# A change to a kernel

A Trainium2 kernel in Tile for eight cores. Each change is traced through the code before it is run; then its result is given, and at the end why.

## The reference

~~~python
import numpy as np
import jax
import jax.numpy as jnp
def _softmax(x, axis=-1):
    return jax.nn.softmax(x, axis=axis)
def _gelu(x):
    return jax.nn.gelu(x, approximate=True)
def _silu(x):
    return jax.nn.silu(x)
def _sigmoid(x):
    return jax.nn.sigmoid(x)
def _layernorm(x, axis=-1, eps=1e-5):
    m = jnp.mean(x, axis=axis, keepdims=True)
    v = jnp.var(x, axis=axis, keepdims=True)
    return (x - m) / jnp.sqrt(v + eps)
def _scatter_add(tgt, idx, src, axis=0):
    return tgt.at[idx].add(src)
def _segment_sum(src, seg, n):
    return jax.ops.segment_sum(src, seg, n)
kernel_name = 'mk_conv_preact_d2_conv_nchw192_8196a7'
def setup_float32(seed: int = 0):
    np.random.seed(seed)
    _w = jnp.asarray
    def _rec_inputs():
        import jax
        import jax.numpy as jnp
        _gk = jax.random.key(0)
        x = -0.0001836 + 1 * jax.random.normal(jax.random.fold_in(_gk, 1), (4, 192, 256, 256), jnp.float32)
        return x
    x = _rec_inputs()
    def _L0_conv_setup():
        import jax, jax.numpy as jnp
        import numpy as np
        P = 8
        DIM = 192
        key = jax.random.key(0)
        k1, k2 = jax.random.split(key)
        x = jax.random.normal(k1, (8, DIM, 256, 256), dtype=jnp.float32)
        w_proj = jax.random.normal(k2, (DIM, DIM), dtype=jnp.float32) * 0.05
        fft_filter = jnp.ones((DIM, 1, 1, P, P // 2 + 1), dtype=jnp.float32)
        return {'x': x, 'w_proj': w_proj, 'fft_filter': fft_filter}
    _L0_conv_all = _L0_conv_setup()
    _L0_conv_in = {k: v for k, v in _L0_conv_all.items() if k in ('w_proj', 'fft_filter', )}
    del _L0_conv_all
    def _L1_conv_setup():
        import jax, jax.numpy as jnp
        import numpy as np
        P = 8
        DIM = 192
        key = jax.random.key(0)
        k1, k2 = jax.random.split(key)
        x = jax.random.normal(k1, (8, DIM, 256, 256), dtype=jnp.float32)
        w_proj = jax.random.normal(k2, (DIM, DIM), dtype=jnp.float32) * 0.05
        fft_filter = jnp.ones((DIM, 1, 1, P, P // 2 + 1), dtype=jnp.float32)
        return {'x': x, 'w_proj': w_proj, 'fft_filter': fft_filter}
    _L1_conv_all = _L1_conv_setup()
    _L1_conv_in = {k: v for k, v in _L1_conv_all.items() if k in ('w_proj', 'fft_filter', )}
    del _L1_conv_all
    return {
        "x": x,
        "L0_conv_w_proj": _L0_conv_in["w_proj"],
        "L0_conv_fft_filter": _L0_conv_in["fft_filter"],
        "L1_conv_w_proj": _L1_conv_in["w_proj"],
        "L1_conv_fft_filter": _L1_conv_in["fft_filter"],
    }
def reference_float32(x, L0_conv_w_proj, L0_conv_fft_filter, L1_conv_w_proj, L1_conv_fft_filter):
    import jax
    import jax.numpy as jnp
    def _L0_conv_ref(x, w_proj, fft_filter):
        import jax, jax.numpy as jnp
        import numpy as np
        P = 8
        DIM = 192
        y = jnp.einsum('oc,bchw->bohw', w_proj, x)
        b, c, h, w = y.shape
        h_n = (P - h % P) % P
        w_n = (P - w % P) % P
        y = jnp.pad(y, ((0, 0), (0, 0), (0, h_n), (0, w_n)), mode='reflect')
        H, W = (y.shape[2], y.shape[3])
        yp = y.reshape(b, c, H // P, P, W // P, P).transpose(0, 1, 2, 4, 3, 5)
        f = jnp.fft.rfft2(yp.astype(jnp.float32))
        f = f * fft_filter
        yp = jnp.fft.irfft2(f, s=(P, P))
        y = yp.transpose(0, 1, 2, 4, 3, 5).reshape(b, c, H, W)
        return y[:, :, :h, :w]
    def _L1_conv_ref(x, w_proj, fft_filter):
        import jax, jax.numpy as jnp
        import numpy as np
        P = 8
        DIM = 192
        y = jnp.einsum('oc,bchw->bohw', w_proj, x)
        b, c, h, w = y.shape
        h_n = (P - h % P) % P
        w_n = (P - w % P) % P
        y = jnp.pad(y, ((0, 0), (0, 0), (0, h_n), (0, w_n)), mode='reflect')
        H, W = (y.shape[2], y.shape[3])
        yp = y.reshape(b, c, H // P, P, W // P, P).transpose(0, 1, 2, 4, 3, 5)
        f = jnp.fft.rfft2(yp.astype(jnp.float32))
        f = f * fft_filter
        yp = jnp.fft.irfft2(f, s=(P, P))
        y = yp.transpose(0, 1, 2, 4, 3, 5).reshape(b, c, H, W)
        return y[:, :, :h, :w]
    def _gn(v, G=32, eps=1e-5):
        B_, C_, H_, W_ = v.shape
        g = v.reshape(B_, G, C_ // G, H_, W_)
        m = jnp.mean(g, axis=(2, 3, 4), keepdims=True)
        s = jnp.var(g, axis=(2, 3, 4), keepdims=True)
        return ((g - m) / jnp.sqrt(s + eps)).reshape(v.shape)
    def _ln_c(v, eps=1e-6):
        m = jnp.mean(v, axis=1, keepdims=True)
        s = jnp.var(v, axis=1, keepdims=True)
        return (v - m) / jnp.sqrt(s + eps)
    def _ln_t(v, eps=1e-5):
        m = jnp.mean(v, axis=-1, keepdims=True)
        s = jnp.var(v, axis=-1, keepdims=True)
        return (v - m) / jnp.sqrt(s + eps)
    def _to_tokens(v):
        B_, C_, H_, W_ = v.shape
        return v.reshape(B_, C_, H_ * W_).transpose(0, 2, 1)
    def _from_tokens(t, like):
        B_, C_, H_, W_ = like.shape
        return t.transpose(0, 2, 1).reshape(B_, C_, H_, W_)
    x = x + _L0_conv_ref(_gn(x), L0_conv_w_proj, L0_conv_fft_filter)
    x = x + _L1_conv_ref(_gn(x), L1_conv_w_proj, L1_conv_fft_filter)
    return x
_drawn_inputs = setup_float32
def setup_float32(seed=0):
    import zlib
    import numpy as np
    out = dict(_drawn_inputs(seed))
    spreads = {'L0_conv_fft_filter': (1.0, 0.2), 'L1_conv_fft_filter': (1.0, 0.2)}
    factors = {}
    for name, (base, spread) in spreads.items():
        noise = np.random.default_rng([zlib.crc32(name.encode()), seed]).standard_normal(out[name].shape)
        drawn = base * np.exp(spread * noise) if base else spread * noise
        out[name] = jnp.asarray(drawn.astype(out[name].dtype))
    for name, factor in factors.items():
        out[name] = (out[name] * factor).astype(out[name].dtype)
    return out
def setup_inputs():
    return {k: jnp.asarray(v).astype(jnp.bfloat16) for k, v in setup_float32(0).items()}
def reference(**inputs):
    out = reference_float32(**{k: v.astype(jnp.float32) for k, v in inputs.items()})
    return jax.tree.map(lambda v: v.astype(jnp.bfloat16), out)
~~~

## The kernel

This version passes the check below.

~~~python
import math
import ml_dtypes
import numpy as np
import concourse.bass as bass
from concourse import mybir
from concourse.libnrt import (
    PhysicalAddress,
    get_dma_mask_from_physical,
    logical_to_physical_core_id,
)
BF = mybir.dt.bfloat16
F32 = mybir.dt.float32
ALU = mybir.AluOpType
AF = mybir.ActivationFunctionType
GROUPS = [list(range(8))]
NB, C, H, W = 4, 192, 256, 256
HC = H // 8
NPX = HC * W
NSLOT = 4
PIECE = 256
EPS = 1e-5
IN_FLIGHT = 1 << 20
def input_shard_spec():
    return {"x": (None, None, ("core_a", "core_b", "hbm"), None)}
def _constants():
    i, j = np.meshgrid(np.arange(8), np.arange(8), indexing="ij")
    def gain(u, v):
        e = np.zeros(40)
        if v in (0, 4):
            e[u * 5 + v] += 0.5
            e[((-u) % 8) * 5 + v] += 0.5
        elif v < 4:
            e[u * 5 + v] = 1.0
        else:
            e[((-u) % 8) * 5 + 8 - v] = 1.0
        return e
    rows, norm, sel, seen = [], [], [], set()
    for u in range(8):
        for v in range(8):
            if (u, v) in seen:
                continue
            m = ((-u) % 8, (-v) % 8)
            seen |= {(u, v), m}
            ph = 2 * np.pi * ((u * i + v * j) % 8) / 8
            fs = [(np.cos(ph), 1 / 64)] if m == (u, v) else [(np.cos(ph), 2 / 64), (np.sin(ph), 2 / 64)]
            for a, n in fs:
                rows.append(np.where(np.abs(a) < 1e-9, 0.0, a).ravel())
                norm.append(n)
                sel.append(gain(u, v))
    basis, norm, sel = np.array(rows), np.array(norm), np.array(sel).T
    fwd = np.zeros((128, 128))
    inv = np.zeros((128, 128))
    sel2 = np.zeros((128, 128))
    for pt in range(2):
        px = (np.arange(8)[:, None] * 16 + pt * 8 + np.arange(8)[None, :]).ravel()
        fr = pt * 64 + np.arange(64)
        fwd[np.ix_(px, fr)] = basis.T
        inv[np.ix_(fr, px)] = basis * norm[:, None]
        sel2[:40, fr] = sel
    ident = np.eye(128)
    glo = np.zeros((128, 128))
    ghi = np.zeros((128, 128))
    glo[np.arange(128), np.arange(128) // 6] = 1
    chi = 128 + np.arange(128) % 64
    ghi[np.arange(128), chi // 6] = 1
    cb = np.concatenate([fwd, inv, sel2, ident, glo, ghi], axis=1).astype(ml_dtypes.bfloat16)
    glot = np.zeros((128, 128))
    ghit = np.zeros((128, 128))
    glot[:32] = glo[:, :32].T
    ghit[:32] = ghi[:, :32].T
    n = 6.0 * H * W
    ones = np.zeros((128, 2))
    ones[:, 0], ones[:, 1] = 1 / n, -1 / n
    cf = np.concatenate([glo[:, :32], ghi[:, :32], glot, ghit, np.eye(128)[:, :32], ones], axis=1).astype(np.float32)
    return cb, cf
def kernel(tc, ins, outs):
    nc = tc.nc
    x, out = ins["x"], outs[0]
    pid = nc.sync.partition_id()
    cb_np, cf_np = _constants()
    cb_d = nc.inline_tensor(cb_np, name="const_bf")
    cf_d = nc.inline_tensor(cf_np, name="const_f32")
    with (
        tc.sbuf_pool(name="keep", bufs=1) as keep,
        tc.sbuf_pool(name="work", bufs=3) as work,
        tc.tile_pool(name="ps", bufs=2, space=bass.MemoryType.PSUM) as ps,
    ):
        every = [keep.tile([8, 64], F32, name=f"every{n}") for n in range(2 * NB)]
        xlo = [keep.tile([128, NPX], BF, name=f"xlo{b}") for b in range(NB)]
        xhi = [keep.tile([128, NPX // 2], BF, name=f"xhi{b}") for b in range(NB)]
        rlo = [keep.tile([128, 7, 2, PIECE], BF, name=f"rlo{s}") for s in range(NSLOT)]
        rhi = [keep.tile([128, 7, PIECE], BF, name=f"rhi{s}") for s in range(NSLOT)]
        with tc.collective(replica_groups=GROUPS, sems=2 * NB + NSLOT + 1, kept=NSLOT,
                           shared_outs=[t[:] for t in every + rlo + rhi]) as cc:
          with tc.manual_schedule(engines={mybir.EngineType.PE, mybir.EngineType.Activation, mybir.EngineType.DVE,
                                           mybir.EngineType.Pool, mybir.EngineType.SP}):
            run(tc, cc, x, out, ins, pid, cb_d, cf_d, keep, work, ps, xlo, xhi, rlo, rhi, every)
def run(tc, cc, x, out, ins, pid, cb_d, cf_d, keep, work, ps, xlo, xhi, rlo, rhi, every_all):
        nc = tc.nc
        def load(b, eng):
            for k in range(2):
                ks = slice(2048 * k, 2048 * k + 2048)
                src = x[b, 0:128].rearrange("c h w -> c (h w)").rearrange("c (s r) -> c s r", s=2)[:, :, ks]
                eng.dma_start(out=xlo[b][:].rearrange("c (s r) -> c s r", s=2)[:, :, ks], in_=src)
                for s in range(2):
                    eng.dma_start(out=xhi[b][64 * s:64 * s + 64, ks],
                                  in_=x[b, 128:192].rearrange("c h w -> c (h w)")[:, 4096 * s + 2048 * k:4096 * s + 2048 * k + 2048])
        cb = keep.tile([128, 768], BF, name="cb")
        cf = keep.tile([128, 354], F32, name="cf")
        nc.scalar.dma_start(out=cb[:], in_=cb_d[:, :])
        nc.scalar.dma_start(out=cf[:], in_=cf_d[:, :])
        load(0, nc.sync)
        fwd, inv, sel, ident, glob, ghib = (cb[:, 128 * n:128 * (n + 1)] for n in range(6))
        glo, ghi = cf[:, 0:32], cf[:, 32:64]
        glot, ghit, i32 = cf[0:32, 64:192], cf[0:32, 192:320], cf[0:32, 320:352]
        pinv, ninv = cf[0:8, 352:353], cf[0:8, 353:354]
        wt, dmul, ddc = [], [], []
        raws, fls, fhs = [], [], []
        def load_weights(layer, eng):
            wp, ff = ins[f"L{layer}_conv_w_proj"], ins[f"L{layer}_conv_fft_filter"]
            raw = keep.tile([128, 512], BF, name=f"raw{layer}")
            fl = keep.tile([128, 40], BF, name=f"fl{layer}")
            fh = keep.tile([128, 40], BF, name=f"fh{layer}")
            f2 = ff.rearrange("o a b u v -> o (a b u v)")
            eng.dma_start(out=raw[:, 0:192], in_=wp[0:128, :])
            eng.dma_start(out=raw[0:64, 256:448], in_=wp[128:192, :])
            eng.dma_start(out=fl[:], in_=f2[0:128, :])
            eng.dma_start(out=fh[0:64], in_=f2[128:192, :])
            eng.dma_start(out=fh[64:128], in_=f2[128:192, :])
            raws.append(raw)
            fls.append(fl)
            fhs.append(fh)
        def weight_parts(layer):
            raw, fl, fh = raws[layer], fls[layer], fhs[layer]
            wnl, wnh = raw[:, 0:256], raw[0:64, 256:512]
            t3 = keep.tile([128, 3, 256], BF, name=f"wt{layer}")
            ft = keep.tile([40, 192], BF, name=f"ft{layer}")
            d2 = keep.tile([128, 384], F32, name=f"d2{layer}")
            dd = keep.tile([128, 2], F32, name=f"ddc{layer}")
            wt.append(t3)
            dmul.append(d2)
            ddc.append(dd)
            nc.gpsimd.memset(t3[:, 1:3, :], 0.0)
            nc.gpsimd.tensor_copy(wnl[:, 192:256], wnl[:, 128:192])
            nc.gpsimd.tensor_copy(wnh[:, 192:256], wnh[:, 128:192])
            def project(n):
                p = ps.tile([128, 512], F32, name="m", tag="m", bufs=1)
                wc = slice(128 * n, 128 * n + 128)
                nc.tensor.matmul(p[:, 64:192], lhsT=wnl[:, wc], rhs=ident, start=True, stop=True)
                nc.tensor.matmul(p[:, 0:64], lhsT=wnh[:, wc], rhs=ident[0:64, 0:64], start=True, stop=True)
                nc.tensor.matmul(p[:, 192:256], lhsT=wnh[:, wc], rhs=ident[0:64, 0:64], start=True, stop=True)
                if n == 0:
                    nc.scalar.copy(t3[:, 0, :], p[:, 0:256])
                else:
                    nc.scalar.copy(t3[0:64, 1, :], p[0:64, 0:256])
                    nc.scalar.copy(t3[64:128, 2, :], p[64:128, 0:256])
            def filters():
                p = ps.tile([128, 512], F32, name="m", tag="m", bufs=1)
                nc.tensor.matmul(p[0:40, 0:128], lhsT=fl[:], rhs=ident, start=True, stop=True)
                nc.tensor.matmul(p[0:40, 128:192], lhsT=fh[0:64], rhs=ident[0:64, 0:64], start=True, stop=True)
                nc.scalar.copy(ft[:], p[0:40, 0:192])
            def gains():
                p = ps.tile([128, 512], F32, name="m", tag="m", bufs=1)
                nc.tensor.matmul(p[:, 0:192], lhsT=sel[0:40, :], rhs=ft[:], start=True, stop=True)
                nc.scalar.copy(d2[:, 0:192], p[:, 0:192])
                nc.scalar.copy(d2[:, 192:256], p[:, 128:192])
                nc.scalar.copy(d2[:, 256:384], p[:, 0:128])
                nc.vector.tensor_scalar_mul(dd[:, 0:1], fl[:, 0:1], -1.0)
                nc.vector.tensor_scalar_mul(dd[:, 1:2], fh[:, 0:1], -1.0)
            return [lambda: project(0), lambda: project(1), filters, gains]
        load_weights(0, nc.scalar)
        load_weights(1, nc.sync)
        epst = keep.tile([32, 2], F32, name="epst")
        nc.vector.memset(epst[:], EPS)
        nc.scalar.activation(epst[:, 1:2], epst[:, 0:1], AF.Sqrt)
        def send_row(layer, b, row_ps):
            row = work.tile([1, 64], F32, name="row", tag="row", bufs=2)
            nc.vector.tensor_copy(row[:], row_ps[0:1, 0:64])
            every, recv = every_all[2 * b + layer], cc.sems[2 * b + layer]
            inc = cc.remote_dma_broadcast_einops(every[:], row[:], remote_sem=recv, repeat="R p f -> S (R p) f")
            cc.wait_inc(recv, inc, acquire=[every[:]])
        def scale_weights(layer, b):
            every = every_all[2 * b + layer]
            p = ps.tile([128, 512], F32, name="m", tag="m", bufs=1)
            nc.tensor.matmul(p[0:32, 0:1], lhsT=every[:, 0:32], rhs=pinv, start=True, stop=True)
            nc.tensor.matmul(p[0:32, 1:2], lhsT=every[:, 32:64], rhs=pinv, start=True, stop=True)
            nc.tensor.matmul(p[0:32, 2:3], lhsT=every[:, 0:32], rhs=ninv, start=True, stop=True)
            st = work.tile([32, 8], F32, name="st", tag="st", bufs=2)
            nc.vector.tensor_copy(st[:, 1:4], p[0:32, 0:3])
            nc.vector.scalar_tensor_tensor(out=st[:, 4:5], in0=st[:, 1:2], scalar=st[:, 3:4], in1=st[:, 2:3], op0=ALU.mult, op1=ALU.add)
            nc.vector.tensor_scalar_max(st[:, 4:5], st[:, 4:5], 0.0)
            yield
            nc.scalar.activation(st[:, 5:6], st[:, 4:5], AF.Sqrt, bias=epst[:, 0:1])
            yield
            nc.vector.reciprocal(st[:, 0:1], st[:, 5:6])
            yield
            p2 = ps.tile([128, 512], F32, name="m", tag="m", bufs=1)
            nc.tensor.matmul(p2[:, 0:2], lhsT=glot, rhs=st[:, 0:2], start=True, stop=True)
            nc.tensor.matmul(p2[:, 2:4], lhsT=ghit, rhs=st[:, 0:2], start=True, stop=True)
            yield
            rc = work.tile([128, 4], F32, name="rc", tag="rc", bufs=2)
            nc.vector.tensor_copy(rc[:], p2[:, 0:4])
            t3 = wt[layer]
            we = work.tile([128, 3, 256], BF, name="we", tag="we", bufs=2)
            nc.vector.tensor_scalar_mul(we[:, 0, :], t3[:, 0, :], rc[:, 0:1])
            nc.vector.tensor_scalar_mul(we[:, 1:3, :], t3[:, 1:3, :], rc[:, 2:3])
            bias = work.tile([128, 2], F32, name="bias", tag="bias", bufs=3)
            mh = work.tile([128, 2, 2], BF, name="mh", tag="mh", bufs=2)
            held = []
            def split_mean():
                for n in range(2):
                    m = rc[:, 2 * n + 1:2 * n + 2]
                    nc.vector.tensor_copy(mh[:, n, 0:1], m)
                    nc.vector.tensor_sub(mh[:, n, 1:2], m, mh[:, n, 0:1])
            def project_mean():
                p3 = ps.tile([128, 512], F32, name="m", tag="m", bufs=1)
                held.append(p3)
                for part, cols, fcol in ((slice(0, 128), slice(64, 192), 0), (slice(0, 64), slice(0, 64), 2), (slice(64, 128), slice(0, 64), 2)):
                    nc.tensor.matmul(p3[part, fcol:fcol + 2], lhsT=we[:, 0, cols], rhs=mh[:, 0, :], start=True, stop=False)
                    nc.tensor.matmul(p3[part, fcol:fcol + 2], lhsT=we[:, 1, cols], rhs=mh[:, 1, :], start=False, stop=True)
            def finish_bias():
                p3 = held[0]
                nc.vector.reduce_sum(bias[:], p3[:, 0:4].rearrange("p (a b) -> p a b", b=2), axis=mybir.AxisListType.X)
                nc.vector.tensor_mul(bias[:], bias[:], ddc[layer][:])
            yield we, bias, {1: [split_mean], 3: [project_mean], 5: [finish_bias]}
        def load_rest():
            every = every_all[0]
            for n in range(1, NB):
                nc.gpsimd.tensor_copy(xlo[n][0:8, :].rearrange("c (k r) -> c k r", k=4)[:, 0:2, 0:1], every[:, 0:2].rearrange("c (k r) -> c k r", r=1))
                for part in (0, 64):
                    nc.gpsimd.tensor_copy(xhi[n][part:part + 8, :].rearrange("c (k r) -> c k r", k=2)[:, :, 0:1], every[:, 0:2].rearrange("c (k r) -> c k r", r=1))
                load(n, nc.sync)
        def square(src, acc, eng, junk=None):
            if junk is None:
                junk = work.tile([128, 1024], BF, name="junk" + eng, tag="junk" + eng, bufs=1)[:, 0:src.shape[1]]
            if eng == "act":
                nc.scalar.activation(junk, src, AF.Square, accum_out=acc)
            else:
                nc.vector.scalar_tensor_tensor(out=junk, in0=src, scalar=1.0, in1=src, op0=ALU.mult, op1=ALU.mult, accum_out=acc)
        def group_rows(s1, s2, nlo, more):
            cols = work.tile([128, 4], F32, name="cols4", tag="cols4", bufs=2)
            for n, (t, m) in enumerate(((s1, nlo[0]), (s2, nlo[1]))):
                nc.vector.reduce_sum(cols[:, 2 * n:2 * n + 1], t[:, 0:m], axis=mybir.AxisListType.X)
                nc.vector.reduce_sum(cols[:, 2 * n + 1:2 * n + 2], t[:, m:], axis=mybir.AxisListType.X)
            row_ps = ps.tile([128, 512], F32, name="m", tag="m", bufs=1)
            for n in range(2):
                nc.tensor.matmul(row_ps[0:1, 32 * n:32 * n + 32], lhsT=cols[:, 2 * n:2 * n + 1], rhs=glo, start=True, stop=False)
                nc.tensor.matmul(row_ps[0:1, 32 * n:32 * n + 32], lhsT=cols[:, 2 * n + 1:2 * n + 2], rhs=ghi, start=False, stop=n == 0)
            nc.tensor.matmul(row_ps[0:1, 32:64], lhsT=more[:], rhs=i32, start=False, stop=True)
            return row_ps
        def natural(b, which, k):
            return xlo[b][:, 2048 * (2 * which + k):2048 * (2 * which + k) + 2048] if which < 2 else xhi[b][:, 2048 * k:2048 * k + 2048]
        def new_tiles():
            return work.tile([128, 3, 16, 8, 16], BF, name="xt", tag="xt", bufs=3)
        def relayout(b, k, which, eng):
            eng.tensor_copy(halves[b][k][:, which].rearrange("c t i w -> c i t w"), natural(b, which, k).rearrange("c (i t w) -> c i t w", i=8, t=16))
        def put_back(b, k, which, eng):
            eng.tensor_copy(natural(b, which, k).rearrange("c (i t w) -> c i t w", i=8, t=16), halves[b][k][:, which].rearrange("c t i w -> c i t w"))
        class LaterStats:
            def __init__(self, b):
                self.b = b
                self.s2 = work.tile([128, 9], F32, name="sq", tag="sq", bufs=2)
                self.sh = work.tile([128, 4], F32, name="sh", tag="sh", bufs=2)
                self.s12 = work.tile([32, 2], F32, name="sx", tag="sx", bufs=2)
                self.cols = work.tile([128, 3], F32, name="cols2", tag="cols2", bufs=2)
                self.scratch = scratch[b - 1]
                self.acc = None
                def parts(f, n):
                    return [lambda m=m: f(m) for m in range(n)]
                self.lows, self.highs = parts(self.low_sum, 32), parts(self.high_sum, 4)
                self.pool, self.pooled, self.squares = parts(self.pool_square, 3), parts(self.pooled_sum, 12), parts(self.act_square, 9)
            def source(self, n):
                return natural(self.b, n // 4, n // 2 % 2)[:, 1024 * (n % 2):1024 * (n % 2) + 1024]
            def low_sum(self, n):
                if n == 0:
                    self.acc = ps.tile([128, 512], F32, name="y", tag="y", bufs=3)
                nc.tensor.matmul(self.acc[:, 0:256], lhsT=glob, rhs=xlo[self.b][:, 256 * n:256 * n + 256], start=(n == 0), stop=(n == 31))
            def pooled_sum(self, n):
                nc.tensor.matmul(self.acc[:, 256:512], lhsT=glob, rhs=self.scratch[:, 256 * n:256 * n + 256], start=(n == 0), stop=(n == 11))
            def high_sum(self, n):
                junk = work.tile([128, 1024], BF, name="junkdve", tag="junkdve", bufs=1)
                nc.vector.tensor_scalar(out=junk[:], in0=xhi[self.b][:, 1024 * n:1024 * n + 1024], scalar1=1.0, scalar2=0.0,
                                        op0=ALU.mult, op1=ALU.add, accum_out=self.sh[:, n:n + 1])
            def pool_square(self, n):
                nc.gpsimd.tensor_mul(self.scratch[:, 1024 * n:1024 * n + 1024], self.source(n), self.source(n))
            def act_square(self, n):
                square(self.source(3 + n), self.s2[:, n:n + 1], "act")
            def total(self):
                nc.vector.reduce_sum(self.s12[:], self.acc[0:32, :].rearrange("p (a b) -> p a b", a=2), axis=mybir.AxisListType.X)
            def add_columns(self):
                nc.vector.reduce_sum(self.cols[:, 0:1], self.s2[:, 0:5], axis=mybir.AxisListType.X)
                nc.vector.reduce_sum(self.cols[:, 1:2], self.s2[:, 5:9], axis=mybir.AxisListType.X)
                nc.vector.reduce_sum(self.cols[:, 2:3], self.sh[:], axis=mybir.AxisListType.X)
            def add_up(self):
                row_ps = ps.tile([128, 512], F32, name="m", tag="m", bufs=1)
                nc.tensor.matmul(row_ps[0:1, 0:32], lhsT=self.s12[:, 0:1], rhs=i32, start=True, stop=False)
                nc.tensor.matmul(row_ps[0:1, 0:32], lhsT=self.cols[:, 2:3], rhs=ghi, start=False, stop=True)
                nc.tensor.matmul(row_ps[0:1, 32:64], lhsT=self.s12[:, 1:2], rhs=i32, start=True, stop=False)
                nc.tensor.matmul(row_ps[0:1, 32:64], lhsT=self.cols[:, 0:1], rhs=glo, start=False, stop=False)
                nc.tensor.matmul(row_ps[0:1, 32:64], lhsT=self.cols[:, 1:2], rhs=ghi, start=False, stop=True)
                send_row(0, self.b, row_ps)
        def first_stats():
            s1, s1b = (ps.tile([128, 512], F32, name="y", tag="y", bufs=3) for _ in range(2))
            sq = work.tile([128, 7], F32, name="sq0", tag="sq0", bufs=1)
            junk = [h[:, 0].rearrange("c t i w -> c (t i w)") for h in halves[0]]
            n = 0
            for k in range(2):
                for which in range(3):
                    src = natural(0, which, k)
                    if (which, k) == (2, 1):
                        for m in range(16):
                            nc.tensor.matmul(s1b[:, 0:128], lhsT=ghib, rhs=src[:, 128 * m:128 * m + 128], start=(m == 0), stop=(m == 15))
                        square(src[:, 0:1024], sq[:, 5:6], "act", junk[0][:, 0:1024])
                        square(src[:, 1024:2048], sq[:, 6:7], "dve", junk[1][:, 0:1024])
                        continue
                    for m in range(4):
                        nc.tensor.matmul(s1[:], lhsT=glob if which < 2 else ghib, rhs=src[:, 512 * m:512 * m + 512], start=(n == 0), stop=(n == 19))
                        n += 1
                    col = 2 * which + k
                    eng = "dve" if which == 2 or (which, k) == (1, 1) else "act"
                    square(src, sq[:, col:col + 1], eng, junk[eng == "dve"])
            s1c = work.tile([32, 2], F32, name="s1c", tag="s1c", bufs=1)
            nc.vector.reduce_sum(s1c[:, 0:1], s1[0:32, :], axis=mybir.AxisListType.X)
            cols = work.tile([128, 2], F32, name="cols", tag="cols", bufs=1)
            nc.vector.reduce_sum(cols[:, 0:1], sq[:, 0:4], axis=mybir.AxisListType.X)
            nc.vector.reduce_sum(cols[:, 1:2], sq[:, 4:7], axis=mybir.AxisListType.X)
            nc.vector.reduce_sum(s1c[:, 1:2], s1b[0:32, 0:128], axis=mybir.AxisListType.X)
            row_ps = ps.tile([128, 512], F32, name="m", tag="m", bufs=1)
            nc.tensor.matmul(row_ps[0:1, 0:32], lhsT=s1c[:, 0:1], rhs=i32, start=True, stop=False)
            nc.tensor.matmul(row_ps[0:1, 0:32], lhsT=s1c[:, 1:2], rhs=i32, start=False, stop=True)
            nc.tensor.matmul(row_ps[0:1, 32:64], lhsT=cols[:, 0:1], rhs=glo, start=True, stop=False)
            nc.tensor.matmul(row_ps[0:1, 32:64], lhsT=cols[:, 1:2], rhs=ghi, start=False, stop=True)
            return row_ps
        halves = {}
        stats = {}
        squares_at = {4 * q + 9 + (0, 4, 2)[w]: [(q, w)] for q in (1, 3, 5) for w in range(3)}
        for q in (6, 7):
            for w in range(3):
                squares_at.setdefault(4 * q + 9 + w, []).append((q, (0, 2, 1)[w]))
        pool_at = {23: (1, 0), 26: (1, 2), 31: (3, 0)}
        scratch = {}
        def pooled_square(b, n):
            return scratch[b][:, 3072 + 1024 * n:4096 + 1024 * n]
        def conv(layer, b, we, bias, hook, acc=None, steps=42):
            d2 = dmul[layer]
            lo = xlo[b][:].rearrange("c (g i w) -> c g i w", g=4, i=8)
            hi = xhi[b][:].rearrange("c (g i w) -> c g i w", g=2, i=8)
            ysbs, zs = {}, {}
            for i in range(steps):
                hook(i)
                if i < 32:
                    xf = halves[b][i // 16][:].rearrange("c n t i w -> c n t (i w)")
                    y = ps.tile([128, 512], F32, name="y", tag="y", bufs=3)
                    for s in range(2):
                        o = y[:, 192 * s:192 * s + 192]
                        cols = slice(64, 256) if s == 0 else slice(0, 192)
                        nc.tensor.matmul(o, lhsT=xf[:, s, i % 16, :], rhs=we[:, 0, cols], start=True, stop=False)
                        nc.tensor.matmul(o, lhsT=xf[:, 2, i % 16, :], rhs=we[:, 1 + s, cols], start=False, stop=True)
                    ysbs[i] = work.tile([128, 384], BF, name="ysb", tag="ysb", bufs=4)
                    nc.scalar.copy(ysbs[i][:], y[:, 0:384])
                if 2 <= i <= 33:
                    n = i - 2
                    if n % 4 == 0:
                        zs[n // 4] = work.tile([128, 4, 384], BF, name="z", tag="z", bufs=2)
                    f = ps.tile([128, 512], F32, name="f", tag="f")
                    nc.tensor.matmul(f[:, 0:384], lhsT=fwd, rhs=ysbs[n][:], start=True, stop=True)
                    nc.vector.tensor_mul(zs[n // 4][:, n % 4, :], f[:, 0:384], d2[:])
                quad, turn = divmod(i - 7, 4)
                if 0 <= quad < 8 and turn < 3:
                    back(layer, b, quad, ((0, 2, 1), (1, 0, 2))[layer][turn], zs[quad], bias, acc, lo, hi)
                if acc is not None and i in pool_at:
                    quad, which = pool_at[i]
                    xf = halves[b][quad // 4][:].rearrange("c n t i w -> c n t (i w)")
                    src = xf[:, which, 4 * (quad % 4) - 4:4 * (quad % 4) + 4, :].rearrange("c t p -> c (t p)")
                    nc.gpsimd.tensor_mul(pooled_square(b, sorted(pool_at).index(i)), src, src)
                for quad, which in squares_at.get(i, ()) if acc is not None else ():
                    if (quad, which) in pool_at.values():
                        continue
                    q0 = quad if quad > 5 else quad - 1
                    col = 5 * which + (quad // 2 if quad < 6 else quad - 3)
                    xf = halves[b][quad // 4][:].rearrange("c n t i w -> c n t (i w)")
                    square(xf[:, which, 4 * (q0 % 4):4 * (quad % 4) + 4, :].rearrange("c t p -> c (t p)"), acc[1][:, col:col + 1],
                           "dve" if which == 1 and quad in (1, 6, 7) else "act")
                yield i
        def back(layer, b, quad, which, z, bias, acc, lo, hi):
            k, qd = divmod(quad, 4)
            xt = halves[b][k]
            xf = xt[:].rearrange("c n t i w -> c n t (i w)")
            zc = (0, 256, 128)[which]
            bcol = bias[:, 0:1] if which < 2 else bias[:, 1:2]
            ts = slice(4 * qd, 4 * qd + 4)
            if layer == 0:
                cps = ps.tile([128, 512], F32, name="c", tag="c")
                dst = xf[:, which, ts, :].rearrange("c t p -> c (t p)")
                on_act = (which == 2 and quad != 6) or (which == 1 and quad < 4)
                if on_act:
                    nc.tensor.matmul(cps[:], lhsT=ident, rhs=dst, start=True, stop=False)
                for t in range(4):
                    nc.tensor.matmul(cps[:, 128 * t:128 * t + 128], lhsT=z[:, t, zc:zc + 128], rhs=inv, start=not on_act, stop=not on_act or t == 3)
                total = acc[0][:, 8 * which + quad:8 * which + quad + 1]
                if on_act:
                    nc.scalar.activation(dst, cps[:], AF.Identity, bias=bcol, accum_out=total)
                else:
                    nc.vector.scalar_tensor_tensor(out=dst, in0=cps[:], scalar=bcol, in1=dst, op0=ALU.add, op1=ALU.add, accum_out=total)
            else:
                cps = ps.tile([128, 8, 64], F32, name="c", tag="c")
                on_act = which == 0 or (b > 0 and which == 1 and quad % 4 == 3)
                if on_act:
                    nc.tensor.matmul(cps[:].rearrange("c i (t w) -> c i t w", t=4), lhsT=ident,
                                     rhs=xt[:, which, ts].rearrange("c t i w -> c i t w"), start=True, stop=False)
                for t in range(4):
                    nc.tensor.matmul(cps[:, :, 16 * t:16 * t + 16], lhsT=z[:, t, zc:zc + 128], rhs=inv, start=not on_act, stop=not on_act or t == 3)
                cs = slice(64 * qd, 64 * qd + 64)
                dst = lo[:, 2 * which + k, :, cs] if which < 2 else hi[:, k, :, cs]
                if on_act:
                    nc.scalar.activation(dst, cps[:], AF.Identity, bias=bcol)
                else:
                    nc.vector.scalar_tensor_tensor(out=dst, in0=cps[:], scalar=bcol, in1=dst, op0=ALU.add, op1=ALU.add)
        rounds = [0]
        issued = []
        def store(dmas):
            for d, s in dmas:
                made = nc.sync.dma_start(out=d, in_=s, cond=(pid == 0), cond_hint=True)
                ahead = 0
                for size, earlier in reversed(issued):
                    if ahead >= IN_FLIGHT:
                        tc.add_manual_dep(made.ins, earlier, mybir.DependencyInfo(mybir.DependencyClass.Sync, mybir.DependencyReason.DATA),
                                          reason="store pacing")
                        break
                    ahead += size
                issued.append((math.prod(s.shape) * 2, made.ins.name))
        olo = [out[b, 0:128].rearrange("c h w -> c (h w)") for b in range(NB)]
        ohi = [out[b, 128:192].rearrange("c h w -> c (h w)") for b in range(NB)]
        def own_store(b, k):
            ks = slice(2048 * k, 2048 * k + 2048)
            s = xlo[b][:].rearrange("c (s r) -> c s r", s=2)[:, :, ks]
            d = olo[b][:, 0:NPX].rearrange("c (s r) -> c s r", s=2)[:, :, ks]
            store([(d[c:c + 64], s[c:c + 64]) for c in (0, 64)])
            store([(ohi[b][:, 4096 * s + 2048 * k:4096 * s + 2048 * k + 2048], xhi[b][64 * s:64 * s + 64, ks]) for s in range(2)])
        def arms():
            for arm in tc.SwitchCoreId([mybir.EngineType.Pool]):
                rank = arm.logical % 8
                phys = [logical_to_physical_core_id(arm.logical - rank + n, arm.node_id_4, trn_type="TRN2") for n in range(8)]
                yield rank, phys, [PhysicalAddress.from_phys(p, node_id=arm.node_id_4) for p in phys]
        ready_sems = cc.kept
        recv_sems = cc.sems[2 * NB:2 * NB + NSLOT]
        local_sem = cc.sems[2 * NB + NSLOT]
        def release(r):
            dl, dh = rlo[r % NSLOT], rhi[r % NSLOT]
            for rank, phys, pa in arms():
                if rank == 0:
                    for n in range(1, 8):
                        mask = get_dma_mask_from_physical(phys[0], phys[n])
                        bits = [1 << m for m in range(16) if mask >> m & 1]
                        cc.remote_sem_update(ready_sems[r % NSLOT], pid=pa[n].pnc, routing_id=pa[n].rid, dma_engine_mask=bits[n % len(bits)],
                                             release=[dl[:], dh[:]], local_sem=local_sem)
        def send_round(b, k, q):
            r = rounds[0]
            rounds[0] += 1
            if r >= NSLOT:
                release(r)
            dl, dh = rlo[r % NSLOT], rhi[r % NSLOT]
            a0 = 2048 * k + PIECE * q
            recv = recv_sems[r % NSLOT]
            for rank, phys, pa in arms():
                if rank == 0:
                    total = sum(3 * bin(get_dma_mask_from_physical(phys[n], phys[0])).count("1") for n in range(1, 8))
                    cc.wait_inc(recv, total, acquire=[dl[:], dh[:]])
                else:
                    cc.wait_inc(ready_sems[r % NSLOT], 1)
                    mask = get_dma_mask_from_physical(phys[rank], phys[0])
                    for dst, src in (
                        (dl[:, rank - 1, 0, :], xlo[b][:, a0:a0 + PIECE]),
                        (dl[:, rank - 1, 1, :], xlo[b][:, 4096 + a0:4096 + a0 + PIECE]),
                        (dh[:, rank - 1, :], xhi[b][:, a0:a0 + PIECE]),
                    ):
                        cc.remote_dma(dst, src, remote_sem=recv, pid=pa[0].pnc, routing_id=pa[0].rid, dma_engine_mask=mask)
            o = olo[b].rearrange("c (n p) -> c n p", p=4096)
            oh = ohi[b].rearrange("c (n p) -> c n p", p=8192)
            store([(o[c:c + 64, 2:16, a0:a0 + PIECE], dl[c:c + 64].rearrange("c n s p -> c (n s) p")) for c in (0, 64)] +
                  [(oh[:, 1:8, 4096 * s + a0:4096 * s + a0 + PIECE], dh[64 * s:64 * s + 64, :, :]) for s in range(2)])
        def at_steps(table):
            def hook(i):
                for f in table.pop(i, ()):
                    f()
            return hook
        def merge(*tables):
            out = {}
            for t in tables:
                for i, fs in t.items():
                    out.setdefault(i, []).extend(fs)
            return out
        def layer_one(b, we, bias, bias_steps, table):
            s1 = work.tile([128, 24], F32, name="s1b", tag="s1b", bufs=2)
            s2 = work.tile([128, 15], F32, name="s2b", tag="s2b", bufs=2)
            s2p = work.tile([32, 1], F32, name="s2p", tag="s2p", bufs=2)
            nc.vector.memset(s2[:], 0.0)
            more = b + 1 < NB
            held = []
            def pooled_sums(n):
                if n == 0:
                    held.append(ps.tile([128, 512], F32, name="y", tag="y", bufs=3))
                for m in range(4):
                    nc.tensor.matmul(held[0][:, 0:256], lhsT=ghib if n == 1 else glob, rhs=pooled_square(b, n)[:, 256 * m:256 * m + 256],
                                     start=(n == m == 0), stop=(n == 2 and m == 3))
            def pooled_total():
                nc.vector.reduce_sum(s2p[:], held[0][0:32, 0:256], axis=mybir.AxisListType.X)
            table = merge(table, bias_steps)
            if more:
                for i in range(38, 42):
                    table.setdefault(i, []).append(lambda: take(stats[b + 1].lows, 4))
            table = merge(table, {33: [lambda: pooled_sums(0), lambda: pooled_sums(1)], 34: [lambda: pooled_sums(2)], 37: [pooled_total]})
            yield from conv(0, b, we, bias, at_steps(table), (s1, s2))
            send_row(1, b, group_rows(s1, s2, (16, 10), s2p))
            if more:
                later = stats[b + 1]
                take(later.lows, 32)
                take(later.pooled, 12)
                take(later.highs, 4)
                take(later.squares, 5 if b else 3)
            if b:
                for which in (1, 2):
                    put_back(b, 0, which, nc.vector)
            for which in (1, 2):
                put_back(b, 1, which, nc.gpsimd)
        def take(parts, n):
            for _ in range(min(n, len(parts))):
                parts.pop(0)()
        def spare(b):
            tiles = new_tiles()
            scratch[b] = tiles[:].rearrange("c n t i w -> c (n t i w)")
            if b + 1 < NB:
                halves[b + 1] = [tiles]
                stats[b + 1] = LaterStats(b + 1)
        def finish(steps):
            for _ in steps:
                pass
        halves[0] = [new_tiles(), new_tiles()]
        for part in weight_parts(0):
            part()
        row = first_stats()
        send_row(0, 0, row)
        load_rest()
        for which in range(3):
            relayout(0, 1, which, nc.gpsimd)
        for r in range(NSLOT):
            release(r)
        parts = weight_parts(1)
        spare(0)
        take(stats[1].pool, 3)
        table = {4 * n + 7: [part] for n, part in enumerate(parts)}
        relayout(0, 0, 0, nc.vector)
        scaling = scale_weights(0, 0)
        for _ in range(4):
            next(scaling)
        relayout(0, 0, 1, nc.vector)
        scaled = next(scaling)
        relayout(0, 0, 2, nc.vector)
        one = layer_one(0, *scaled, table)
        for b in range(NB):
            finish(one)
            more = b + 1 < NB
            table = {}
            def at(i, f):
                table.setdefault(i, []).append(f)
            if more:
                for which in range(3):
                    at(1 + which, lambda which=which, b=b: relayout(b + 1, 0, which, nc.gpsimd))
                later = stats[b + 1]
                for n in range(5):
                    at(4 + 4 * n, lambda: take(later.squares, 1))
                at(17 if b == 0 else 9, later.add_columns)
                at(21 if b == 0 else 13, later.add_up)
            def first_rounds(b=b, more=more):
                own_store(b, 0)
                if more:
                    halves[b + 1].append(new_tiles())
                for q in range(3):
                    send_round(b, 0, q)
                    if more:
                        relayout(b + 1, 1, q, nc.gpsimd)
            at(22, first_rounds)
            scaling = scale_weights(1, b)
            next(scaling)
            next(scaling)
            if more:
                take(later.squares, 2)
            *_, (we, bias, bias_steps) = scaling
            if more:
                later.total()
            if b == 0:
                for which in (1, 2):
                    put_back(b, 0, which, nc.vector)
            two = conv(1, b, we, bias, at_steps(merge(table, bias_steps)), steps=38)
            scaling = scale_weights(0, b + 1) if more else None
            for i in two:
                if more and i in ((20, 22, 24, 26, 28) if b else (26, 27, 28, 29, 30)):
                    scaled = next(scaling)
                if more and i == 31:
                    break
            if more:
                one = layer_one(b + 1, *scaled, {})
                for _ in two:
                    next(one)
                spare(b + 1)
            else:
                finish(two)
            own_store(b, 1)
            for n in range(3, 13):
                send_round(b, n // 8, n % 8)
                if b + 2 < NB:
                    take(stats[b + 2].pool, 1)
                if more:
                    for _ in range(4 if n % 2 else 3):
                        next(one, None)
            if more:
                finish(one)
            for q in range(5, 8):
                send_round(b, 1, q)
        for rank, phys, pa in arms():
            if rank == 0:
                cc.wait_inc(local_sem, 7 * 16 * NB, block_collective=True)
~~~

## The check

Each version is built for the chip and then run in the instruction-level simulator with its race detector on. The run must end, and the outputs must be finite and agree with the reference within bounds. A version can fail by a data race, a semaphore race, a deadlock, NaN or inf, wrong values, a read of memory that it has not written, or a refusal by the build. The simulator fills memory that was never written with NaN and refuses most reads of bytes that still belong to an earlier tile. Tile gives a tile its slot at its first write; tiles of one tag take their slots in the order in which the code first writes them, while other ready work may be reordered; a deadlock over slots is found when the kernel is built.

## Change 1, to the kernel above

~~~diff
--- before.py
+++ after.py
@@ -259,16 +259,18 @@
         class LaterStats:
             def __init__(self, b):
                 self.b = b
-                self.s2 = work.tile([128, 9], F32, name="sq", tag="sq", bufs=2)
+                self.s2 = work.tile([128, 12], F32, name="sq", tag="sq", bufs=2)
                 self.sh = work.tile([128, 4], F32, name="sh", tag="sh", bufs=2)
-                self.s12 = work.tile([32, 2], F32, name="sx", tag="sx", bufs=2)
+                self.s1c = work.tile([32, 1], F32, name="sx", tag="sx", bufs=2)
                 self.cols = work.tile([128, 3], F32, name="cols2", tag="cols2", bufs=2)
                 self.scratch = scratch[b - 1]
                 self.acc = None
                 def parts(f, n):
                     return [lambda m=m: f(m) for m in range(n)]
                 self.lows, self.highs = parts(self.low_sum, 32), parts(self.high_sum, 4)
-                self.pool, self.pooled, self.squares = parts(self.pool_square, 3), parts(self.pooled_sum, 12), parts(self.act_square, 9)
+                self.pool, self.pooled, self.squares = [], [], parts(self.act_square, 12)
+                if b == 1:
+                    self.pool, self.pooled, self.squares = parts(self.pool_square, 3), parts(self.pooled_sum, 3), self.squares[3:]
             def source(self, n):
                 return natural(self.b, n // 4, n // 2 % 2)[:, 1024 * (n % 2):1024 * (n % 2) + 1024]
             def low_sum(self, n):
@@ -276,7 +278,9 @@
                     self.acc = ps.tile([128, 512], F32, name="y", tag="y", bufs=3)
                 nc.tensor.matmul(self.acc[:, 0:256], lhsT=glob, rhs=xlo[self.b][:, 256 * n:256 * n + 256], start=(n == 0), stop=(n == 31))
             def pooled_sum(self, n):
-                nc.tensor.matmul(self.acc[:, 256:512], lhsT=glob, rhs=self.scratch[:, 256 * n:256 * n + 256], start=(n == 0), stop=(n == 11))
+                junk = work.tile([128, 1024], BF, name="junkdve", tag="junkdve", bufs=1)
+                nc.vector.tensor_scalar(out=junk[:], in0=self.scratch[:, 1024 * n:1024 * n + 1024], scalar1=1.0, scalar2=0.0,
+                                        op0=ALU.mult, op1=ALU.add, accum_out=self.s2[:, n:n + 1])
             def high_sum(self, n):
                 junk = work.tile([128, 1024], BF, name="junkdve", tag="junkdve", bufs=1)
                 nc.vector.tensor_scalar(out=junk[:], in0=xhi[self.b][:, 1024 * n:1024 * n + 1024], scalar1=1.0, scalar2=0.0,
@@ -284,19 +288,18 @@
             def pool_square(self, n):
                 nc.gpsimd.tensor_mul(self.scratch[:, 1024 * n:1024 * n + 1024], self.source(n), self.source(n))
             def act_square(self, n):
-                square(self.source(3 + n), self.s2[:, n:n + 1], "act")
+                square(self.source(n), self.s2[:, n:n + 1], "act")
             def total(self):
-                nc.vector.reduce_sum(self.s12[:], self.acc[0:32, :].rearrange("p (a b) -> p a b", a=2), axis=mybir.AxisListType.X)
+                nc.vector.reduce_sum(self.s1c[:], self.acc[0:32, 0:256], axis=mybir.AxisListType.X)
             def add_columns(self):
-                nc.vector.reduce_sum(self.cols[:, 0:1], self.s2[:, 0:5], axis=mybir.AxisListType.X)
-                nc.vector.reduce_sum(self.cols[:, 1:2], self.s2[:, 5:9], axis=mybir.AxisListType.X)
+                nc.vector.reduce_sum(self.cols[:, 0:1], self.s2[:, 0:8], axis=mybir.AxisListType.X)
+                nc.vector.reduce_sum(self.cols[:, 1:2], self.s2[:, 8:12], axis=mybir.AxisListType.X)
                 nc.vector.reduce_sum(self.cols[:, 2:3], self.sh[:], axis=mybir.AxisListType.X)
             def add_up(self):
                 row_ps = ps.tile([128, 512], F32, name="m", tag="m", bufs=1)
-                nc.tensor.matmul(row_ps[0:1, 0:32], lhsT=self.s12[:, 0:1], rhs=i32, start=True, stop=False)
+                nc.tensor.matmul(row_ps[0:1, 0:32], lhsT=self.s1c[:], rhs=i32, start=True, stop=False)
                 nc.tensor.matmul(row_ps[0:1, 0:32], lhsT=self.cols[:, 2:3], rhs=ghi, start=False, stop=True)
-                nc.tensor.matmul(row_ps[0:1, 32:64], lhsT=self.s12[:, 1:2], rhs=i32, start=True, stop=False)
-                nc.tensor.matmul(row_ps[0:1, 32:64], lhsT=self.cols[:, 0:1], rhs=glo, start=False, stop=False)
+                nc.tensor.matmul(row_ps[0:1, 32:64], lhsT=self.cols[:, 0:1], rhs=glo, start=True, stop=False)
                 nc.tensor.matmul(row_ps[0:1, 32:64], lhsT=self.cols[:, 1:2], rhs=ghi, start=False, stop=True)
                 send_row(0, self.b, row_ps)
         def first_stats():
@@ -515,7 +518,6 @@
             if more:
                 later = stats[b + 1]
                 take(later.lows, 32)
-                take(later.pooled, 12)
                 take(later.highs, 4)
                 take(later.squares, 5 if b else 3)
             if b:
@@ -568,9 +570,10 @@
                     at(1 + which, lambda which=which, b=b: relayout(b + 1, 0, which, nc.gpsimd))
                 later = stats[b + 1]
                 for n in range(5):
-                    at(4 + 4 * n, lambda: take(later.squares, 1))
-                at(17 if b == 0 else 9, later.add_columns)
-                at(21 if b == 0 else 13, later.add_up)
+                    at(3 + 3 * n, lambda: take(later.squares, 1))
+                    at(4 + 3 * n, lambda: take(later.pooled, 1))
+                at(17, later.add_columns)
+                at(21, later.add_up)
             def first_rounds(b=b, more=more):
                 own_store(b, 0)
                 if more:
@@ -594,7 +597,7 @@
             two = conv(1, b, we, bias, at_steps(merge(table, bias_steps)), steps=38)
             scaling = scale_weights(0, b + 1) if more else None
             for i in two:
-                if more and i in ((20, 22, 24, 26, 28) if b else (26, 27, 28, 29, 30)):
+                if more and i in (26, 27, 28, 29, 30):
                     scaled = next(scaling)
                 if more and i == 31:
                     break
~~~

### Trace

1. Hunks in order.
   - `__init__`: `sq` grows from 9 to 12 columns. `s12` becomes `s1c` [32,1], tag `sx`. `squares` has 12 parts and the pool lists are empty, except at b == 1: 3 pool parts, 3 pooled parts, `squares[3:]`.
   - `pooled_sum`: three DVE `tensor_scalar` sums of 1024 columns of `self.scratch` into `s2[:, n]`, through tag `junkdve`, in place of twelve matmuls into the `y` bank.
   - `act_square`: source index n instead of 3 + n.
   - `total`: reads `acc[0:32, 0:256]`.
   - `add_columns`: splits 0:8 and 8:12.
   - `add_up`: one matmul less.
   - `layer_one`: `take(later.pooled, 12)` removed.
   - Main loop: squares at 3 + 3n, pooled at 4 + 3n, `add_columns` at 17 and `add_up` at 21 for every b.
   - Scaling of the next image at 26..30 for every b.

2. Is every column of `s2` written before `add_columns`? For `stats[1]`, the parts are `squares[3:]`, that is 9 lambdas bound to m = 3..11. `layer_one(0)` takes 3 (m = 3,4,5). `take(later.squares, 2)` takes m = 6,7. The hooks at steps 3, 6, 9, 12 and 15 take m = 8, 9, 10, 11 and nothing. Columns 3..11 are filled. The pooled hooks at steps 4, 7 and 10 fill columns 0, 1, 2, and those at 13 and 16 find an empty list. `add_columns` at step 17 sees all twelve. For `stats[2]` and `stats[3]`, `layer_one` takes 5, then 2, then 5, which is 12. No NaN column is left.

3. Do the columns match the channel halves? `source(n)` uses `natural(self.b, n // 4, ...)`. n = 0..7 gives which 0 and 1, in `xlo`; n = 8..11 gives which 2, in `xhi`. `add_columns` sums 0:8 with `glo` and 8:12 with `ghi`, so the split is right. The old split, 0:5 of columns offset by 3, was the same boundary.

4. `total`: `low_sum` writes `acc[:, 0:256]` over 32 matmuls, start at n = 0 and stop at n = 31. The reduce reads only those columns, so the unwritten 256:512 half is not touched. Before the change the second `start` in that bank fell after the first group had ended; it is now gone. `s1c` [32,1] as `lhsT` with `i32` [32,32] contracts over 32 partitions and gives [1,32]. The shapes close.

5. `add_up`: columns 32:64 open with `cols[:, 0:1]`, `start=True`, and close with `cols[:, 1:2]`, `start=False, stop=True`. The group in 0:32 has already ended when the second start clears the bank's bits. The Trainium skill's PSUM page says only bits are cleared, not data, so 0:32 keeps its sum.

6. Legality of the new `tensor_scalar`: `in0` is an SBUF bf16 slice [128,1024], out is the `junkdve` tile of the same shape, and `accum_out` is an F32 [128,1] slice. It has the same form as the printed `high_sum`. `self.scratch` is an AP from `rearrange("c n t i w -> c (n t i w)")`, width 3·16·8·16 = 6144, so 0:3072 is in bounds. `junkdve` has one slot and its users are all on DVE in code order; no cycle of slots follows from it.

7. What does `self.scratch` hold when `pooled_sum` reads it? `spare(0)` does `tiles = new_tiles()`, `scratch[b] = tiles[:].rearrange(...)`, then `halves[b + 1] = [tiles]` and `LaterStats(1)`, whose `self.scratch = scratch[b - 1]` is `scratch[0]`. So `stats[1].scratch` and `halves[1][0]` are the same bytes. `take(stats[1].pool, 3)` writes x² of image 1 to columns 0:1024, 1024:2048 and 2048:3072 on Pool.

8. Who else writes columns 0:3072 before the sums? In the main loop at b = 0, `at(1 + which, lambda ...: relayout(b + 1, 0, which, nc.gpsimd))` registers steps 1, 2 and 3. `relayout(1, 0, which)` writes `halves[1][0][:, which]`, which is columns 2048·which to 2048·which + 2048: 0:2048 at step 1, 2048:4096 at step 2, 4096:6144 at step 3. Formerly `take(later.pooled, 12)` ended inside `layer_one(0)`, and `finish(one)` runs before these steps are issued.

9. Now the first pooled hook is `at(4 + 3 * n, ...)` with n = 0, step 4. `conv` calls `hook(i)` with i rising, so the code order is: relayout 0 at step 1, relayout 1 at step 2, relayout 2 at step 3, then pooled 0 at step 4 reading 0:1024, pooled 1 at step 7 reading 1024:2048, pooled 2 at step 10 reading 2048:3072. All three read bytes already overwritten by plain x. Is there an earlier call that would drain the list? The only other `take(later.pooled, ...)` is removed, so no.

10. Is this a race or a stale-tile read? It is the same live tile, with the write before the read in code order. Tile derives the DVE wait on the Pool copy from that order, so the read is ordered and its bytes are written. The result is finite but wrong: columns 0..2 of `s2` hold sums of x, not of x².

11. Size of the error. Image 1's low channels have 8192 pixels each on this core, 3072 of them summed as x, with mean near 0. Every core does the same, so for groups 0..20 the second moment is about 5120/8192 = 0.625 instead of 1. `scale_weights(0, 1)` then gives 1/sqrt(0.625) ≈ 1.265 for those channels. The first convolution's term, of deviation about 0.05·sqrt(192) ≈ 0.7, gains nearly 26 percent over about two thirds of its input channels. An error around 0.1 to 0.2 stands in the image, against an output deviation near 1.2 or more, far above bf16 rounding. The variance stays positive, so neither `tensor_scalar_max` nor `reciprocal` meets zero.

12. Images 2 and 3: `pool` and `pooled` are empty, `squares` read `xlo`/`xhi` of image b + 1 directly, and the only writers of those, `put_back` and layer 1's `back`, come later for that image. Their statistics are right. `take(stats[b + 2].pool, 1)` is a no-op.

13. Timing of the later steps: `add_up` at 21 takes the single `m` slot after `finish_bias` at 5 has read `p3`. The scaling at 26..30 makes five `next` calls, and `scale_weights` has five yields, the last giving `we, bias, ...`; the loop breaks at 31. `send_row(0, ...)` precedes the first `next(scaling)` for every b. `add_up` moves to 21 and its reader to 26, so no order is inverted and no wait loses its increment.

14. Weighing: one fault, certain on every schedule since the order is the code's own. `pooled_sum` for image 1 reads `halves[1][0]` after `relayout` has replaced the squares. Nothing met earlier in build or run stops the kernel. The forecast is that the run ends, with finite outputs, and image 1 disagrees with the reference. The check's exact bounds are not printed, which leaves a small doubt.

Verdict before the run: it gives wrong values (chance of passing: 4 in 100).

### Result

The version gave wrong values.

~~~text
AssertionError: relative error 4.258436e-02 > 2e-2
assert 0.0425843556341687 < 0.02
~~~

## Trying a fix

Steps 8 and 9 of the trace found this fault. The 4.258436e-02 against the limit 2e-2 fits it: the pooled hooks at steps 4, 7 and 10 sum plain x of image 1. They must run before the `relayout` at step 1, so all three move to step 0.

~~~diff
--- before.py
+++ after.py
@@ -572,5 +572,5 @@
                 for n in range(5):
                     at(3 + 3 * n, lambda: take(later.squares, 1))
-                    at(4 + 3 * n, lambda: take(later.pooled, 1))
+                at(0, lambda: take(later.pooled, 3))
                 at(17, later.add_columns)
                 at(21, later.add_up)
~~~

At step 0 the three sums read the Pool squares, and the `relayout` copies at steps 1 and 2 wait for those reads. The squares were issued before `layer_one(0)`, so Pool and DVE form no cycle. `junkdve` stays on one engine, columns 0 to 2 are filled well before step 17, and images 2 and 3 have empty lists. No buffer is added; a second, smaller error hidden by the first is the remaining risk. Chance of passing: 93 in 100.

The patched version passed the check.

The run confirms that sums placed ahead of the relayouts bring the error within 2e-2; the patched version was not run on a chip. The patch cures the fault, and gives up the spread over steps 4, 7 and 10. "They must run before the `relayout` at step 1" is too strict: the third sum reads 2048:3072, first overwritten at step 2. Moving the b = 0 relayouts after step 10 would be another place to mend.

## Why change 1 failed

Two names for one live tile give a write and a read of the same bytes one order, the one in which the code issues them, here the order in which the hooks run. Tile makes a later read wait for an earlier write of the same bytes, which excludes a race but keeps whatever value the code put there last. A sum of squares must therefore stand in the code before the first relayout that covers its columns.

Before the change, `take(later.pooled, 12)` inside `layer_one(0)` protected these lines. A chip would be harmed as well, because the program itself computes the wrong moment.

The trace in hindsight. The cause was reached correctly, and the run of the patched version bears it out. Steps 7 to 9 decided it. Step 11's 5120/8192 = 0.625 and 1.265 recount correctly, but its "nearly 26 percent" is a slip: 1.265 is a gain of a little over 26 percent.

Step 12 is false in "the only writers of those, `put_back` and layer 1's `back`": `load` and the `tensor_copy` lines of `load_rest` also write `xlo` and `xhi` of images 2 and 3. They stand earlier in the code, so those statistics are still right.

The result settles step 14's doubt about the bound: it is 2e-2. The trace named no second fault, and the patched version showed none in the check.

To carry over. When a change delays a read of a scratch area that is also a later stage's tile under another name, list that tile's writers by step and check that none of the later stage's writes to the bytes read now comes before the delayed read.
